# A change to a kernel

A Trainium2 kernel in Tile for eight cores. Each change is traced through the code before it is run; then its result is given, and at the end why.

## The inputs

From the reference program:

~~~python
kernel_name = 'mk_recurrent_d1_jaxref_r4_e8a0e9'
~~~

The reference program's inputs, by name, type and shape, before any split over the cores:

~~~text
L0_attn_x: bfloat16 [16, 512, 256]
L0_attn_w_in: bfloat16 [768, 256]
L0_attn_b_in: bfloat16 [768]
L0_attn_w_out: bfloat16 [256, 256]
L0_attn_b_out: bfloat16 [256]
L0_ffn_gate_w: bfloat16 [8, 256]
L0_ffn_w_gate: bfloat16 [8, 128, 256]
L0_ffn_w_up: bfloat16 [8, 128, 256]
L0_ffn_w_down: bfloat16 [8, 256, 128]
~~~

## The kernel

This version passes the check below.

~~~python
from concourse import mybir, masks, bass
from concourse.libnrt import get_dma_mask_from_physical, logical_to_physical_core_id, PhysicalAddress
CORE = ("core_a", "core_b", "hbm")
BF = mybir.dt.bfloat16
F32 = mybir.dt.float32
ALU = mybir.AluOpType
ACT = mybir.ActivationFunctionType
AX = mybir.AxisListType
SYNC = mybir.DependencyInfo(mybir.DependencyClass.Sync, mybir.DependencyReason.DATA)
FULL = 128 * 128
NT = 15
def input_shard_spec():
    return {"L0_attn_x": (CORE, None, None), "L0_ffn_w_gate": (CORE, None, None),
            "L0_ffn_w_up": (CORE, None, None), "L0_ffn_w_down": (CORE, None, None)}
def kernel(tc, ins, outs):
    nc = tc.nc
    x, out = ins["L0_attn_x"], outs[0]
    xv = x.rearrange("b (t p) d -> p (b t) d", p=128)
    ov = out.rearrange("(r b) (t p) d -> p r (b t) d", p=128, b=2)
    from contextlib import ExitStack
    with ExitStack() as es:
        const = es.enter_context(tc.sbuf_pool(name="const", bufs=1))
        work = es.enter_context(tc.sbuf_pool(name="work", bufs=2))
        ppool = es.enter_context(tc.sbuf_pool(name="pp", bufs=4))
        psA = es.enter_context(tc.psum_pool(name="psA", bufs=2))
        psB = es.enter_context(tc.psum_pool(name="psB", bufs=2))
        psM = es.enter_context(tc.psum_pool(name="psM", bufs=2))
        xs = const.tile([128, 8, 256], BF, name="xs")
        win_n = const.tile([128, 6, 256], BF, name="win_n")
        wiv = ins["L0_attn_w_in"].rearrange("(e p) d -> p e d", p=128)
        gw_n = const.tile([8, 256], BF, name="gw_n")
        we_n = const.tile([128, 6, 128], BF, name="we_n")
        wout_n = const.tile([128, 2, 256], BF, name="wout_n")
        bq_n = const.tile([128, 2], BF, name="bq_n")
        bv_n = const.tile([128, 2], BF, name="bv_n")
        bo_n = const.tile([1, 256], BF, name="bo_n")
        nc.sync.dma_start(out=xs[:, 0:2, :], in_=xv[:, 0:2, :])
        nc.scalar.dma_start(out=win_n[:, 0:4, :], in_=wiv[:, 0:4, :])
        nc.sync.dma_start(out=xs[:, 2:4, :], in_=xv[:, 2:4, :])
        nc.scalar.dma_start(out=bq_n[:], in_=ins["L0_attn_b_in"][0:256].rearrange("(e p) -> p e", p=128))
        nc.sync.dma_start(out=xs[:, 4:8, :], in_=xv[:, 4:8, :])
        nc.scalar.dma_start(out=gw_n[:], in_=ins["L0_ffn_gate_w"][:, :])
        nc.sync.dma_start(out=we_n[:, 0:2, :], in_=ins["L0_ffn_w_gate"].rearrange("o i (k d) -> i (o k) d", k=2))
        nc.scalar.dma_start(out=we_n[:, 2:4, :], in_=ins["L0_ffn_w_up"].rearrange("o i (k d) -> i (o k) d", k=2))
        nc.sync.dma_start(out=we_n[:, 4:6, :], in_=ins["L0_ffn_w_down"].rearrange("o (k p) i -> p (o k) i", p=128))
        nc.sync.dma_start(out=win_n[:, 4:6, :], in_=wiv[:, 4:6, :])
        nc.sync.dma_start(out=wout_n[:], in_=ins["L0_attn_w_out"].rearrange("(e p) d -> p e d", p=128))
        nc.sync.dma_start(out=bv_n[:], in_=ins["L0_attn_b_in"][512:768].rearrange("(e p) -> p e", p=128))
        nc.sync.dma_start(out=bo_n[:], in_=ins["L0_attn_b_out"].rearrange("(o d) -> o d", o=1))
        E = mybir.EngineType
        ms = es.enter_context(ExitStack())
        acts = ExitStack()
        acts.enter_context(tc.manual_schedule(engines={E.Activation}))
        hs = ExitStack()
        hs.enter_context(tc.manual_schedule(engines={E.DVE, E.Pool}))
        ident = const.tile([128, 128], BF, name="ident")
        masks.make_identity(nc, ident[:])
        shift = const.tile([128, 1], F32, name="shift")
        nc.vector.memset(shift[:], -64.0)
        mh = const.tile([128, 8], F32, name="mh")
        nc.vector.memset(mh[:], -0.5)
        ones = const.tile([128, 128], BF, name="ones")
        nc.vector.memset(ones[:], 1.0)
        mV = const.tile([128, 4], F32, name="mV")
        it = const.tile([128, 8], F32, name="it")
        nc.gpsimd.iota(it[:], [[1, 8]], base=-8, channel_multiplier=0, allow_small_or_imprecise_dtypes=True)
        pidx = const.tile([128, 1], mybir.dt.int32, name="pidx")
        nc.gpsimd.iota(pidx[:], [[0, 1]], base=0, channel_multiplier=1)
        hidx = const.tile([128, 1], mybir.dt.int32, name="hidx")
        nc.vector.tensor_scalar(hidx[:], pidx[:], 4, 3, ALU.logical_shift_right, ALU.bitwise_and)
        hf = const.tile([128, 1], F32, name="hf")
        nc.vector.tensor_copy(hf[:], hidx[:])
        for v in range(4):
            nc.vector.tensor_scalar(mV[:, v:v + 1], hf[:], float(v), None, ALU.is_equal)
        keep = const.tile([128, 2, 128], BF, name="keep")
        nc.gpsimd.affine_select(keep[:, 0, :], ones[:], pattern=[[1, 128]], compare_op=ALU.is_ge, fill=0.0, base=0, channel_multiplier=-1)
        nc.gpsimd.affine_select(keep[:, 1, :], ones[:], pattern=[[-1, 128]], compare_op=ALU.is_ge, fill=0.0, base=0, channel_multiplier=1)
        utri = const.tile([128, 128], BF, name="utri")
        nc.gpsimd.affine_select(utri[:], ones[:], pattern=[[1, 128]], compare_op=ALU.is_gt, fill=0.0, base=0, channel_multiplier=-1)
        k128 = const.tile([128, 8], F32, name="k128")
        nc.gpsimd.iota(k128[:], [[128, 8]], base=0, channel_multiplier=0, allow_small_or_imprecise_dtypes=True)
        jidx = const.tile([128, NT], F32, name="jidx")
        nc.gpsimd.iota(jidx[:], [[1, NT]], base=0, channel_multiplier=0, allow_small_or_imprecise_dtypes=True)
        ltri = const.tile([128, 8, 8], F32, name="ltri")
        nc.gpsimd.memset(ltri[:], 1.0)
        nc.gpsimd.affine_select(ltri[:], ltri[:], pattern=[[1, 8], [-1, 8]], compare_op=ALU.is_gt, fill=0.0, base=0, channel_multiplier=0)
        xd = nc.dram_tensor("xd", [NT * 128, 256], BF)
        yd = nc.dram_tensor("yd", [NT * 128, 256], BF)
        zt = const.tile([128, 256], BF, name="zt")
        nc.gpsimd.memset(zt[:], 0.0)
        def zero_xd():
            nc.gpsimd.dma_start(out=xd.rearrange("(j p) d -> p j d", p=128), in_=zt[:].unsqueeze(1).to_broadcast([128, NT, 256]))
        front = [0]
        def wtile(shape, dt):
            front[0] += 1
            if front[0] % 2 and ("moe" not in stored or "moe_done" in stored):
                return psM.tile(shape, dt, tag="w", name="wm")
            return psB.tile(shape, dt, tag="w", name="wb")
        stored = {}
        deferred = []
        def defer(f):
            if slots[0]:
                deferred.append(f)
            else:
                f()
        slots = [False]
        def evac(dst, src):
            nc.vector.tensor_copy(dst, src)
        stats = const.tile([128, 8, 6], F32, name="stats")
        mv = const.tile([128, 8, 2], F32, name="mv")
        rstd = const.tile([128, 8], F32, name="rstd")
        ve = const.tile([128, 8], F32, name="ve")
        xn = const.tile([128, 8, 256], BF, name="xn")
        xT = const.tile([128, 2, 8, 128], BF, name="xT")
        xnT = const.tile([128, 2, 8, 128], BF, name="xnT")
        def tposes(dst, src, p, copy):
            ps = wtile([128, 2, 2, 128], BF)
            for j in range(2):
                for dk in range(2):
                    nc.tensor.transpose(ps[:, dk, j, :], src[:, 2 * p + j, dk * 128:(dk + 1) * 128], ident[:])
            if copy is evac:
                evac(dst[:, :, 2 * p:2 * p + 2, :], ps[:])
            else:
                defer(lambda: copy(dst[:, :, 2 * p:2 * p + 2, :], ps[:]))
        def bn(p):
            for t in range(2 * p, 2 * p + 2):
                nc.vector.bn_stats(stats[:, t, :], xs[:, t, :])
        def agg(p):
            ts = slice(2 * p, 2 * p + 2)
            for t in range(2 * p, 2 * p + 2):
                nc.vector.bn_aggr(mv[:, t, :], stats[:, t, :])
            nc.vector.tensor_scalar(ve[:, ts], mv[:, ts, 1], 1e-5, None, ALU.add)
            nc.gpsimd.tensor_tensor(rstd[:, ts], ve[:, ts], mh[:, ts], ALU.pow)
        normed = set()
        def normalise(p):
            if p in normed:
                return
            normed.add(p)
            for t in range(2 * p, 2 * p + 2):
                nc.vector.tensor_scalar(xn[:, t, :], xs[:, t, :], mv[:, t, 0:1], rstd[:, t:t + 1], ALU.subtract, ALU.mult)
        def norm(p):
            normalise(p)
            tposes(xnT, xn, p, nc.scalar.copy if p < 2 else evac)
        def norm_w(t):
            if t in (4, 6):
                normalise(t // 2)
            xweight(t)
        winT = const.tile([128, 2, 6, 128], BF, name="winT")
        woT = const.tile([128, 2, 2, 128], BF, name="woT")
        bq = const.tile([128, 2], F32, name="bq")
        qT = const.tile([128, 2, 1024], BF, name="qT")
        kX = const.tile([128, 4, 2, 1024], BF, name="kX")
        v1 = const.tile([128, 8, 16, 17], BF, name="v1")
        co = const.tile([128, 256], BF, name="co")
        def win_qk():
            ps = wtile([128, 2, 4, 128], BF)
            for e in (0, 2, 1, 3):
                for dk in range(2):
                    nc.tensor.transpose(ps[:, dk, e, :], win_n[:, e, dk * 128:(dk + 1) * 128], ident[:])
            nc.scalar.copy(winT[:, :, 0:4, :], ps[:])
        def win_vo():
            ps = wtile([128, 2, 4, 128], BF)
            for e in range(2):
                for dk in range(2):
                    nc.tensor.transpose(ps[:, dk, e, :], win_n[:, 4 + e, dk * 128:(dk + 1) * 128], ident[:])
                    nc.tensor.transpose(ps[:, dk, 2 + e, :], wout_n[:, e, dk * 128:(dk + 1) * 128], ident[:])
            evac(winT[:, :, 4:6, :], ps[:, :, 0:2, :])
            evac(woT[:], ps[:, :, 2:4, :])
        kfull = const.tile([128, 2, 1024], BF, name="kfull")
        def kproj(p, et):
            sl = slice(256 * p, 256 * p + 256)
            ps = wtile([128, 256], F32)
            for dk in range(2):
                nc.tensor.matmul(ps[:], winT[:, dk, 2 + et, :], xnT[:, dk, 2 * p:2 * p + 2, :], start=dk == 0, stop=dk == 1)
            def out(copy):
                copy(kfull[:, et, sl], ps[:])
                for v in range(4):
                    nc.vector.tensor_scalar(kX[:, v, et, sl], kfull[:, et, sl], mV[:, v:v + 1], None, ALU.mult)
            if p < 2:
                defer(lambda: out(nc.scalar.copy))
            else:
                out(nc.vector.tensor_copy)
        def qproj(p, et):
            sl = slice(256 * p, 256 * p + 256)
            pq = wtile([128, 256], F32)
            for dk in range(2):
                nc.tensor.matmul(pq[:], winT[:, dk, et, :], xnT[:, dk, 2 * p:2 * p + 2, :], start=dk == 0, stop=dk == 1)
            if p < 2:
                defer(lambda: nc.scalar.activation(qT[:, et, sl], pq[:], ACT.Identity, bias=bq[:, et:et + 1]))
            else:
                nc.vector.tensor_scalar(qT[:, et, sl], pq[:], bq[:, et:et + 1], None, ALU.add)
        def qk(p, et):
            kproj(p, et)
            qproj(p, et)
        def vproj(p):
            t = 2 * p
            ps = wtile([128, 2, 256], F32)
            for j in range(2):
                for dk in range(2):
                    nc.tensor.matmul(ps[:, j, :], xnT[:, dk, t + j, :], winT[:, dk, 4:6, :], start=dk == 0, stop=dk == 1)
            src = ps[:].rearrange("p j (h c) -> p j h c", c=16)
            evac(v1[:, t:t + 2, :, 0:16], src)
        def co_row():
            ps = wtile([1, 256], F32)
            for dk in range(2):
                nc.tensor.matmul(ps[:], bv_n[:, dk:dk + 1], woT[:, dk, :, :], start=dk == 0, stop=False)
            nc.tensor.matmul(ps[:], ones[0:1, 0:1], bo_n[:], start=False, stop=True)
            nc.vector.tensor_copy(co[0:1, :], ps[:])
        xw = const.tile([128, 8, 256], BF, name="xw")
        rw = const.tile([128, 8], F32, name="rw")
        slot = const.tile([128, 8], mybir.dt.uint32, name="slot")
        eid = const.tile([128, NT], mybir.dt.int32, name="eid")
        R8 = [128, 8, 8]
        gwT = const.tile([128, 2, 8], BF, name="gwT")
        def gw_t():
            psg = wtile([128, 2, 8], BF)
            for dk in range(2):
                nc.tensor.transpose(psg[:, dk, :], gw_n[:, dk * 128:(dk + 1) * 128], ident[0:8, 0:8])
            evac(gwT[:], psg[:])
        def routing():
            lg = wtile([128, 9, 8], F32)
            for t in range(8):
                for dk in range(2):
                    nc.tensor.matmul(lg[:, t, :], xT[:, dk, t, :], gwT[:, dk, :], start=dk == 0, stop=dk == 1)
            for dk in range(2):
                nc.tensor.matmul(lg[:, 8, :], ones[:], gwT[:, dk, :], start=dk == 0, stop=dk == 1)
            G = const.tile([128, 8], F32, name="G")
            nc.vector.tensor_copy(G[:], lg[:, 8, :])
            yield 0
            with tc.high_priority():
                L = const.tile(R8, F32, name="L")
                nc.vector.tensor_tensor(L[:], G[:].unsqueeze(1).to_broadcast(R8), mv[:, :, 0:1].to_broadcast(R8), ALU.mult)
                nc.vector.tensor_tensor(L[:], lg[:, 0:8, :], L[:], ALU.subtract)
                top = const.tile([128, 8], F32, name="top")
                nc.vector.tensor_reduce(top[:], L[:], AX.X, ALU.max)
                eq = const.tile(R8, F32, name="eq")
                nc.vector.tensor_tensor(eq[:], L[:], top[:].unsqueeze(2).to_broadcast(R8), ALU.is_equal)
                nc.vector.tensor_tensor(eq[:], eq[:], it[:].unsqueeze(1).to_broadcast(R8), ALU.mult)
                first = const.tile([128, 8], F32, name="first")
                nc.vector.tensor_reduce(first[:], eq[:], AX.X, ALU.min)
                oh = const.tile(R8, BF, name="oh")
                nc.vector.tensor_tensor(oh[:], it[:].unsqueeze(1).to_broadcast(R8), first[:].unsqueeze(2).to_broadcast(R8), ALU.is_equal)
                rk = wtile([128, 9, 8], F32)
                nc.tensor.matmul(rk[:, 0:8, :], utri[:], oh[:], start=True, stop=False, skip_group_check=True)
                for t in range(8):
                    if t == 0:
                        nc.tensor.matmul(rk[:, 8, :], ones[:], oh[:, 0, :], start=False, stop=False, skip_group_check=True)
                        nc.tensor.matmul(rk[:, 1:8, :], ones[:], oh[:, 0:1, :].to_broadcast([128, 7, 8]), start=False, stop=False, skip_group_check=True)
                    else:
                        nc.tensor.matmul(rk[:, t + 1:9, :], ones[:], oh[:, t:t + 1, :].to_broadcast([128, 8 - t, 8]), start=False, stop=t == 7, skip_group_check=True)
                z = const.tile([128, 8], F32, name="z")
                nc.vector.tensor_tensor(z[:], top[:], rstd[:], ALU.mult)
                tot = const.tile([128, 8], F32, name="tot")
                nc.vector.tensor_copy(tot[:], rk[:, 8, :])
                tmp = const.tile(R8, F32, name="tmp")
                nc.vector.tensor_tensor(tmp[:], tot[:].unsqueeze(2).to_broadcast(R8), k128[:].unsqueeze(1).to_broadcast(R8), ALU.is_gt)
                ce = const.tile([128, 8], F32, name="ce")
                nc.vector.tensor_reduce(ce[:], tmp[:], AX.X, ALU.add)
                nc.vector.tensor_tensor(tmp[:], ltri[:], ce[:].unsqueeze(1).to_broadcast(R8), ALU.mult)
                be = const.tile([128, 8], F32, name="be")
                nc.vector.tensor_reduce(be[:], tmp[:], AX.X, ALU.add)
                b128 = const.tile([128, 8], F32, name="b128")
                nc.vector.tensor_scalar(b128[:], be[:], 128.0, None, ALU.mult)
                tmp2 = const.tile(R8, F32, name="tmp2")
                nc.vector.tensor_tensor(tmp2[:], rk[:, 0:8, :], b128[:].unsqueeze(1).to_broadcast(R8), ALU.add)
                nc.vector.tensor_tensor(tmp2[:], tmp2[:], oh[:], ALU.mult)
                sf = const.tile([128, 8], F32, name="sf")
                nc.vector.tensor_reduce(sf[:], tmp2[:], AX.X, ALU.add)
                nc.vector.tensor_copy(slot[:], sf[:])
                nc.vector.tensor_tensor(be[:], be[:], ce[:], ALU.add)
                R15 = [128, NT, 8]
                tmp3 = const.tile(R15, F32, name="tmp3")
                nc.vector.tensor_tensor(tmp3[:], jidx[:].unsqueeze(2).to_broadcast(R15), be[:].unsqueeze(1).to_broadcast(R15), ALU.is_ge)
                ef = const.tile([128, NT], F32, name="ef")
                nc.vector.tensor_reduce(ef[:], tmp3[:], AX.X, ALU.add)
                nc.vector.tensor_scalar(eid[:], ef[:], 7.0, None, ALU.min)
            yield 3
            nc.scalar.activation(rw[:], z[:], ACT.Tanh, scale=0.5)
            nc.vector.tensor_scalar(rw[:], rw[:], 0.5, 0.5, ALU.mult, ALU.add)
        scat = []
        def xweight(t):
            nc.vector.tensor_scalar(xw[:, t, :], xn[:, t, :], rw[:, t:t + 1], None, ALU.mult)
        def scatter(t):
            i = nc.gpsimd.indirect_dma_start(out=xd[:, :], out_offset=bass.IndirectOffsetOnAxis(ap=slot[:, t:t + 1], axis=0), in_=xw[:, t, :], in_offset=None)
            for p in scat:
                tc.declare_no_dep(i.ins, p.ins.name, reason="slots are unique")
            scat.append(i)
        wmine = const.tile([128, 768], BF, name="wmine")
        wall = const.tile([128, 8, 768], BF, name="wall")
        def wexp():
            ps = wtile([128, 6, 128], BF)
            for i in range(6):
                nc.tensor.transpose(ps[:, i, :], we_n[:, i, :], ident[:])
            def share():
                evac(wmine[:].rearrange("p (i c) -> p i c", c=128), ps[:])
                with tc.collective(replica_groups=[list(range(8))], shared_outs=[wall[:]], sems=1) as cc:
                    cc.remote_dma_broadcast_einops(wall[:], wmine[:], remote_sem=cc.sems[0], repeat="R p f -> S p R f")
                    cc.wait_inc(cc.sems[0], 16, acquire=[wall[:]])
            share()
        xsrt = const.tile([128, NT, 256], BF, name="xsrt")
        ysil = const.tile([128, NT, 256], BF, name="ysil")
        gt = const.tile([128, 8, 256], BF, name="gt")
        groups = [(0, 4), (4, 8), (8, 12), (12, 15)]
        regs = {}
        def moe_load():
            for g0, g1 in groups:
                ld = nc.sync.dma_start(out=xsrt[:, g0:g1, :], in_=xd[g0 * 128:g1 * 128, :].rearrange("(j p) d -> p j d", p=128))
                for p in scat:
                    tc.add_manual_dep(ld.ins, p.ins.name, SYNC, reason="sorted rows")
            _, vals = nc.values_load_multi_w_load_instructions(eid[0:1, 0:NT], engines=[mybir.EngineType.PE], min_val=0, max_val=7,
                                                               skip_runtime_bounds_check_because="clamped to 0..7 above")
            for j in range(NT):
                regs[j] = vals[j]
        pairs = [(j, min(j + 2, NT)) for j in range(0, NT, 2)]
        live = {}
        def moe_t(p):
            g0, g1 = pairs[p]
            n = g1 - g0
            ps = psB.tile([128, 2, 2, 128], BF, tag="w", name="wt")
            for j in range(n):
                for dk in range(2):
                    nc.tensor.transpose(ps[:, dk, j, :], xsrt[:, g0 + j, dk * 128:(dk + 1) * 128], ident[:])
            xsT = live[p, "x"] = work.tile([128, 2, 2, 128], BF, tag="xsT", name="xsT")
            evac(xsT[:, :, 0:n, :], ps[:, :, 0:n, :])
        def moe_gu(p):
            g0, g1 = pairs[p]
            gu = live[p, "gu"] = psM.tile([128, 2, 2, 128], F32, tag="w", name="gu")
            xsT = live.pop((p, "x"))
            for j in range(g1 - g0):
                for i in range(2):
                    for dk in range(2):
                        o = 256 * i + 128 * dk
                        nc.tensor.matmul(gu[:, i, j, :], wall[:, bass.ds(regs[g0 + j], 1), o:o + 128], xsT[:, dk, j, :], start=dk == 0, stop=dk == 1)
        def moe_h(p):
            g0, g1 = pairs[p]
            n = g1 - g0
            gu = live.pop((p, "gu"))
            th = work.tile([128, 2, 128], F32, tag="th")
            nc.scalar.activation(th[:, 0:n, :], gu[:, 0, 0:n, :], ACT.Tanh, scale=0.5)
            hh = live[p, "h"] = work.tile([128, 2, 128], BF, tag="hh", bufs=3, name="hh")
            nc.vector.scalar_tensor_tensor(th[:, 0:n, :], th[:, 0:n, :], 1.0, gu[:, 0, 0:n, :], ALU.add, ALU.mult)
            nc.vector.tensor_tensor(hh[:, 0:n, :], th[:, 0:n, :], gu[:, 1, 0:n, :], ALU.mult)
        def moe_y(p):
            g0, g1 = pairs[p]
            hh = live.pop((p, "h"))
            yp = live[p, "y"] = psM.tile([128, 2, 256], F32, tag="w", name="yp")
            for j in range(g1 - g0):
                nc.tensor.matmul(yp[:, j, :], hh[:, j, :], wall[:, bass.ds(regs[g0 + j], 1), 512:768], start=True, stop=True)
        def moe_s(p):
            g0, g1 = pairs[p]
            n = g1 - g0
            yp = live.pop((p, "y"))
            ty = work.tile([128, 2, 256], F32, tag="ty")
            nc.scalar.activation(ty[:, 0:n, :], yp[:, 0:n, :], ACT.Tanh, scale=0.25)
            nc.vector.scalar_tensor_tensor(ysil[:, g0:g1, :], ty[:, 0:n, :], 1.0, yp[:, 0:n, :], ALU.add, ALU.mult)
            if p % 2:
                g0 -= 2
                nc.sync.dma_start(out=yd[g0 * 128:g1 * 128, :].rearrange("(j p) d -> p j d", p=128), in_=ysil[:, g0:g1, :])
        def moe_pipe():
            n = len(pairs)
            for k in range(2 * n + 5):
                for f, at in ((moe_s, 6), (moe_h, 3), (moe_y, 5), (moe_gu, 2), (moe_t, 0)):
                    if k >= at and (k - at) % 2 == 0 and (k - at) // 2 < n:
                        f((k - at) // 2)
                yield
        def gather(t):
            nc.gpsimd.indirect_dma_start(out=gt[:, t, :], out_offset=None, in_=yd[:, :], in_offset=bass.IndirectOffsetOnAxis(ap=slot[:, t:t + 1], axis=0))
        NCH = 8
        mine = const.tile([128, NCH, 256], BF, name="mine")
        recv = [const.tile([128, 8, 1, 256], BF, name=f"recv{i}") for i in range(NCH)]
        P = {}
        ops = [(b, kt, et, v) for b in range(2) for kt in range(4) for et in range(2) for v in range(4)]
        PS = {}
        def span(kt):
            return max(kt - 1, 0), min(kt + 2, 4)
        def score(i):
            b, kt, et, v = ops[i]
            g0, g1 = span(kt)
            n = (g1 - g0) * 128
            ps = PS[i] = psA.tile([128, 2, 512], F32, tag="s", name="s")
            for j in range(2):
                r = 64 * j
                nc.tensor.matmul(ps[:, j, 0:n], kX[r:r + 64, v, et, b * 512 + kt * 128:b * 512 + kt * 128 + 128],
                                 qT[r:r + 64, et, b * 512 + g0 * 128:b * 512 + g1 * 128], start=True, stop=True)
        def expo(i, on_dve):
            b, kt, et, v = ops[i]
            g0, g1 = span(kt)
            n = (g1 - g0) * 128
            if (b, kt) not in P:
                P[(b, kt)] = ppool.tile([128, 16, 384], BF, tag="P", name="P")
            Pt = P[(b, kt)]
            h0 = et * 8 + v
            off = (g0 - (kt - 1)) * 128
            nc.scalar.activation(Pt[:, h0:h0 + 5:4, off:off + n], PS.pop(i)[:, :, 0:n], ACT.Exp, bias=shift[:, 0:1], scale=0.25)
            if (b, kt, et) == (1, 3, 1):
                blk = Pt[:, h0:h0 + 5:4, 0:128]
                nc.vector.tensor_tensor(blk, blk, keep[:, 0:1, :].to_broadcast([128, 2, 128]), ALU.mult)
            elif v == 3:
                hs = slice(et * 8, et * 8 + 8)
                for side in range(2):
                    if kt == 3 * side:
                        continue
                    blk = Pt[:, hs, 256 * side:256 * side + 128]
                    if on_dve:
                        nc.vector.tensor_tensor(blk, blk, keep[:, side:side + 1, :].to_broadcast([128, 8, 128]), ALU.mult)
                    else:
                        sg = 2 * side - 1
                        nc.gpsimd.affine_select(blk, blk, pattern=[[0, 8], [-sg, 128]], compare_op=ALU.is_ge, fill=0.0, base=0, channel_multiplier=sg)
        sbuf_s = const.tile([128, 8, 256], F32, name="sbuf_s")
        ctxs = {}
        rds = const.tile([128, 8, 16], F32, name="rds")
        flags = const.tile([128, 8], F32, name="flags")
        def check_rows(cc):
            cl = work.tile([128, 8, 16], F32, tag="sg", name="cl")
            nc.vector.tensor_scalar(cl[:], rds[:], 1e-33, 1e31, ALU.max, ALU.min)
            nc.vector.tensor_tensor(cl[:], cl[:], rds[:], ALU.is_equal)
            cb = const.tile([128, 1], BF, name="cb")
            with nc.allow_low_precision(reason="counts up to 128"):
                nc.vector.tensor_reduce(cb[:], cl[:], AX.XY, ALU.add)
            pf = psB.tile([128, 1], F32, tag="w", name="pf")
            nc.tensor.matmul(pf[:], ones[:], cb[:], start=True, stop=True)
            fm = const.tile([128, 1], F32, name="fm")
            nc.vector.tensor_copy(fm[:], pf[:])
            cc.remote_dma_broadcast_einops(flags[:], fm[:], remote_sem=cc.sems[NCH], repeat="R p f -> S p (R f)")
            cc.wait_inc(cc.sems[NCH], 16, acquire=[flags[:]])
        def fallback():
            st = ppool.tile([128, 16, 384], BF, tag="P", name="st")
            kf, qf, vf, mf, xf = st[:, 0:8, :], st[:, 8, 0:256], st[:, 9:12, 0:272], st[:, 12, :], st[:, 13, 0:256]
            fb = ppool.tile([128, 16, 384], BF, tag="P", name="fb")
            mk = fb[:, 14:16, :].rearrange("p a b -> p (a b)")
            nc.vector.memset(mk[:, 128:512], 0.0)
            nc.vector.memset(mk[:, 0:128], -1e30)
            nc.vector.memset(mk[:, 512:640], -1e30)
            for d in (1, 3):
                sg = 2 - d
                nc.gpsimd.affine_select(mk[:, 128 * d:128 * d + 128], mk[:, 128 * d:128 * d + 128], pattern=[[sg, 128]],
                                        compare_op=ALU.is_ge, fill=-1e30, base=0, channel_multiplier=-sg)
            with tc.For_i(0, 2) as b, tc.For_i(0, 2) as half:
                for j2 in range(2):
                    tq = b * 4 + half * 2 + j2
                    k0 = b * 512 + half * 128
                    nc.vector.tensor_copy(qf.rearrange("p (e q) -> p e q", e=2), qT[:, :, bass.ds(b * 512 + half * 256 + j2 * 128, 128)])
                    nc.vector.tensor_copy(kf.rearrange("p (v e) k -> p v e k", e=2), kX[:, :, :, bass.ds(k0, 384)])
                    nc.vector.tensor_copy(vf, v1[:, bass.ds(b * 4 + half, 3), :, :].rearrange("p t h c -> p t (h c)"))
                    nc.vector.tensor_copy(mf, mk[:, bass.ds((2 - j2) * 128 - half * 128, 384)])
                    nc.vector.tensor_copy(xf.unsqueeze(1), xn[:, bass.ds(tq, 1), :])
                    cp = psM.tile([128, 16, 17], F32, tag="w", name="fcp")
                    for g in range(8):
                        et, v = g // 4, g % 4
                        ps = psA.tile([128, 2, 512], F32, tag="s", name="fs")
                        for j in range(2):
                            r = 64 * j
                            nc.tensor.matmul(ps[:, j, 0:384], qf[r:r + 64, et * 128:et * 128 + 128], kf[r:r + 64, 2 * v + et, :], start=True, stop=False)
                        for j in range(2):
                            nc.tensor.matmul(ps[:, j, 0:384], ident[:], mf, start=False, stop=True)
                        mx = work.tile([128, 2], F32, tag="rd", name="mx")
                        nc.vector.tensor_reduce(mx[:], ps[:, :, 0:384], AX.X, ALU.max)
                        nc.vector.tensor_scalar(mx[:], mx[:], -0.25, None, ALU.mult)
                        pq = fb[:, 4 * (g % 2):4 * (g % 2) + 2, :]
                        for j in range(2):
                            nc.scalar.activation(pq[:, j, :], ps[:, j, 0:384], ACT.Exp, bias=mx[:, j:j + 1], scale=0.25)
                        pt = psB.tile([128, 2, 3, 128], BF, tag="w", name="fpt")
                        pk = fb[:, 4 * (g % 2) + 2:4 * (g % 2) + 4, :]
                        for j in range(2):
                            for k in range(3):
                                nc.tensor.transpose(pt[:, j, k, :], pq[:, j, k * 128:(k + 1) * 128], ident[:])
                        nc.vector.tensor_copy(pk, pt[:].rearrange("p j k c -> p j (k c)"))
                        for j in range(2):
                            h = et * 8 + v + 4 * j
                            for k in range(3):
                                nc.tensor.matmul(cp[:, h, :], pk[:, j, k * 128:(k + 1) * 128], vf[:, k, 17 * h:17 * h + 17], start=k == 0, stop=k == 2)
                    rd = work.tile([128, 16], F32, tag="fr", name="fr")
                    nc.vector.reciprocal(rd[:], cp[:, :, 16])
                    ctx = work.tile([128, 16, 16], BF, tag="ctx", name="ctx")
                    nc.vector.tensor_tensor(ctx[:], cp[:, :, 0:16], rd[:].unsqueeze(2).to_broadcast([128, 16, 16]), ALU.mult)
                    cf = ctx[:].rearrange("p a b -> p (a b)")
                    pc = psB.tile([128, 2, 128], BF, tag="w", name="fpc")
                    for dk in range(2):
                        nc.tensor.transpose(pc[:, dk, :], cf[:, dk * 128:(dk + 1) * 128], ident[:])
                    cT = work.tile([128, 2, 128], BF, tag="cT")
                    nc.vector.tensor_copy(cT[:], pc[:])
                    po = psB.tile([128, 256], F32, tag="w", name="fpo")
                    nc.tensor.matmul(po[:], ident[:], xf, start=True, stop=False)
                    nc.tensor.matmul(po[:], ones[:], co[:], start=False, stop=False)
                    for dk in range(2):
                        nc.tensor.matmul(po[:], cT[:, dk, :], woT[:, dk, :, :], start=False, stop=dk == 1)
                    sg = work.tile([128, 1, 256], F32, tag="sg", name="fsg")
                    nc.vector.scalar_tensor_tensor(sg[:], po[:].unsqueeze(1), 0.25, gt[:, bass.ds(tq, 1), :], ALU.mult, ALU.mult)
                    nc.vector.tensor_tensor(mine[:, bass.ds(tq, 1), :], sg[:], xs[:, bass.ds(tq, 1), :], ALU.add)
            with tc.collective(replica_groups=[list(range(8))], shared_outs=[r[:] for r in recv], sems=NCH) as cc:
                for t in range(8):
                    send(cc, t)
        def weigh(t, cp):
            rd = rds[:, t, :]
            nc.vector.reciprocal(rd, cp[:, :, 16])
            ctx = ctxs[t] = work.tile([128, 16, 16], BF, tag="ctx", name="ctx")
            nc.vector.tensor_tensor(ctx[:], cp[:, :, 0:16], rd.unsqueeze(2).to_broadcast([128, 16, 16]), ALU.mult)
        def pv(t, cp, heads):
            b, qt = t // 4, t % 4
            kts = [k for k in (qt - 1, qt, qt + 1) if 0 <= k < 4]
            for h in heads:
                for k in kts:
                    o = (qt - (k - 1)) * 128
                    nc.tensor.matmul(cp[:, h, :], P[(b, k)][:, h, o:o + 128], v1[:, b * 4 + k, h, :], start=k == kts[0], stop=k == kts[-1])
        def finish_a(t):
            cp = wtile([128, 16, 17], F32)
            pv(t, cp, range(8))
            yield 0
            pv(t, cp, range(8, 16))
            weigh(t, cp)
            yield 1
        def out_bias(t, po):
            nc.tensor.matmul(po[:], ident[:], xn[:, t, :], start=True, stop=False)
            nc.tensor.matmul(po[:], ones[:], co[:], start=False, stop=False)
        def finish_b(t, po=None):
            cf = ctxs[t][:].rearrange("p a b -> p (a b)")
            ps = wtile([128, 2, 128], BF)
            for dk in range(2):
                nc.tensor.transpose(ps[:, dk, :], cf[:, dk * 128:(dk + 1) * 128], ident[:])
            cT = work.tile([128, 2, 128], BF, tag="cT")
            nc.vector.tensor_copy(cT[:], ps[:])
            yield 1
            if po is None:
                po = wtile([128, 256], F32)
                out_bias(t, po)
            for dk in range(2):
                nc.tensor.matmul(po[:], cT[:, dk, :], woT[:, dk, :, :], start=False, stop=dk == 1)
            if t < SPLIT and not (t in gathered and now[0] >= gathered[t] + 3):
                nc.vector.tensor_copy(sbuf_s[:, t, :], po[:])
                stored[t] = 1
            else:
                combine(t, po[:])
            yield
        done = {}
        gathered = {}
        def send(cc, i):
            (nc.scalar if i >= 6 else nc.sync).dma_start(out=ov[:, 0, i, :], in_=mine[:, i, :])
            for arm in tc.SwitchCoreId([mybir.EngineType.Pool, mybir.EngineType.SP]):
                rank = arm.logical % 8
                base = arm.logical - rank
                phys = [logical_to_physical_core_id(base + r, arm.node_id_4, trn_type="TRN2") for r in range(8)]
                if rank == 0:
                    cc.wait_entry_barrier(synchronizes=[recv[i][:]])
                    inc = sum(bin(get_dma_mask_from_physical(phys[r], phys[0])).count("1") for r in range(1, 8))
                    cc.wait_inc(cc.sems[i], inc, acquire=[recv[i][:]])
                    nc.sync.dma_start(out=ov[:, 1:8, i, :], in_=recv[i][:, 1:8, 0, :])
                else:
                    pa = PhysicalAddress.from_phys(phys[0], node_id=arm.node_id_4)
                    cc.remote_dma(recv[i][:, rank, :, :], mine[:, i:i + 1, :], remote_sem=cc.sems[i], pid=pa.pnc,
                                  routing_id=pa.rid, dma_engine_mask=get_dma_mask_from_physical(phys[rank], phys[0]))
        def combine(t, src):
            sg = work.tile([128, 256], F32, tag="sg")
            nc.vector.scalar_tensor_tensor(sg[:], src, 0.25, gt[:, t, :], ALU.mult, ALU.mult)
            nc.vector.tensor_tensor(mine[:, t, :], sg[:], xs[:, t, :], ALU.add)
            done[t] = now[0]
        SPLIT = 6
        now = [0]
        def one(cost, f, *a):
            f(*a)
            yield cost
        def both(t):
            yield from finish_a(t)
            yield from finish_b(t)
        with ms:
            r = routing()
            bn(0)
            agg(0)
            win_qk()
            bn(1)
            tposes(xT, xs, 0, nc.scalar.copy)
            norm(0)
            agg(1)
            tposes(xT, xs, 1, nc.scalar.copy)
            nc.gpsimd.tensor_copy(bq[:], bq_n[:])
            zero_xd()
            bn(2)
            agg(2)
            bn(3)
            agg(3)
            qk(0, 0)
            gw_t()
            normalise(1)
            tposes(xT, xs, 2, nc.scalar.copy)
            tposes(xT, xs, 3, nc.scalar.copy)
            nc.gpsimd.memset(v1[:, :, :, 16:17], 1.0)
            nc.gpsimd.memset(co[:], 0.0)
            score(0)
            score(1)
            next(r)
            hs.close()
            acts.close()
            def route():
                yield from r
            state = dict(routed=None, loaded=None, moe=None)
            sent = []
            def route_then_note():
                yield from route()
                state["routed"] = now[0]
            def moe_all():
                stored["moe"] = 1
                yield from moe_pipe()
                state["moe"] = now[0]
                stored["moe_done"] = 1
            def piece(f, *a):
                f(*a)
                yield 0
            def pieces(*fs):
                for f in fs:
                    f[0](*f[1:])
                    yield 0
            bg = [(0, route_then_note()), (0, pieces((kproj, 0, 1), (qproj, 0, 1), (norm, 1), (kproj, 1, 0), (qproj, 1, 0), (kproj, 1, 1), (qproj, 1, 1), (wexp,), (win_vo,), (vproj, 0), (vproj, 1), (co_row,), (norm, 2), (norm, 3), (kproj, 2, 0), (qproj, 2, 0), (qproj, 3, 0)))]
            bg += [(18, both(0)), (0, pieces((kproj, 2, 1), (qproj, 2, 1), (qproj, 3, 1), (kproj, 3, 0), (kproj, 3, 1))),
                   (26, both(1)), (0, pieces((vproj, 2), (vproj, 3))), (34, both(2)), (34, both(3)), (50, both(4)), (57, both(5))]
            moe_q = [(0, moe_all())]
            class Chains:
                def __init__(self, queue, width):
                    self.queue, self.width, self.active = queue, width, []
                def step(self, i):
                    while True:
                        while len(self.active) < self.width and self.queue and self.queue[0][0] <= i:
                            self.active.append([i, self.queue.pop(0)[1]])
                        for c in self.active:
                            if c[0] <= i:
                                break
                        else:
                            return False
                        self.active.remove(c)
                        self.active.append(c)
                        try:
                            c[0] = i + 1 + (next(c[1]) or 0)
                            return True
                        except StopIteration:
                            self.active.remove(c)
                def left(self):
                    return bool(self.queue or self.active)
            bgs, moes = Chains(bg, 2), Chains(moe_q, 1)
            cc = None
            slots[0] = True
            for i in range(64):
                now[0] = i
                expo(i, (state["routed"] is not None and state["loaded"] is None) or (state["moe"] is not None and i < state["moe"] + 14) or i >= 56)
                for f in deferred:
                    f()
                deferred.clear()
                if i + 2 < 64:
                    score(i + 2)
                if state["routed"] is not None and i > state["routed"] and len(scat) < 8:
                    norm_w(len(scat))
                    scatter(len(scat))
                    if len(scat) == 8:
                        moe_load()
                        state["loaded"] = i
                elif state["moe"] is not None and i > state["moe"] and len(gathered) < 8:
                    t = len(gathered)
                    gather(t)
                    gathered[t] = i
                if state["loaded"] is not None and i >= state["loaded"] + 8:
                    moes.step(i)
                bgs.step(i)
                if i < 8:
                    bgs.step(i)
                for t in range(SPLIT):
                    if t in stored and t not in done and t in gathered and i >= gathered[t] + 5:
                        combine(t, sbuf_s[:, t, :])
                        break
                if i == 61:
                    cps = {t: wtile([128, 16, 17], F32) for t in (7, 6)}
                    pv(7, cps[7], range(8))
                if i == 62:
                    pv(6, cps[6], range(8))
                if cc is None and state["loaded"] is not None:
                    cc = ms.enter_context(tc.collective(replica_groups=[list(range(8))], shared_outs=[r[:] for r in recv] + [flags[:]], sems=NCH + 1))
                for t in range(8):
                    if t in done and t not in sent and i >= done[t] + 4:
                        send(cc, t)
                        sent.append(t)
                        break
            i = 64
            while moes.left():
                moes.step(i)
                i += 1
            for t in range(len(gathered), 8):
                gather(t)
            while bgs.left():
                bgs.step(i)
                i += 1
            for t in range(SPLIT):
                if t not in done:
                    combine(t, sbuf_s[:, t, :])
            for t in range(6):
                if t not in sent:
                    send(cc, t)
            last = (8, 12, 9, 13, 10, 14, 11, 15)
            fin = {}
            for t in (7, 6):
                pv(t, cps[t], last)
                po = wtile([128, 256], F32)
                out_bias(t, po)
                fin[t] = finish_b(t, po=po)
                weigh(t, cps[t])
                for _ in fin[t]:
                    pass
            send(cc, 7)
            check_rows(cc)
            send(cc, 6)
        low = const.tile([1, 1], F32, name="low")
        nc.vector.tensor_reduce(low[:], flags[0:1, :], AX.X, ALU.min)
        good = const.tile([1, 1], mybir.dt.int32, name="good")
        nc.vector.tensor_copy(good[:], low[:])
        count = nc.values_load(good[0:1, 0:1], min_val=0, max_val=128 * 128, skip_runtime_bounds_check_because="a count of 128 x 128 rows")
        with tc.If(count < FULL):
            fallback()
~~~

## The check

Each version is built for the chip and then run in the instruction-level simulator with its race detector on. The run must end, and the outputs must be finite and agree with the reference within bounds. A version can fail by a data race, a semaphore race, a deadlock, NaN or inf, wrong values, a read of memory that it has not written, or a refusal by the build. The simulator fills memory that was never written with NaN and refuses most reads of bytes that still belong to an earlier tile. Tile gives a tile its slot at its first write; tiles of one tag take their slots in the order in which the code first writes them, while other ready work may be reordered; a deadlock over slots is found when the kernel is built.

## Change 1, to the kernel above

~~~diff
--- before.py
+++ after.py
@@ -417,6 +417,7 @@
             cb = const.tile([128, 1], BF, name="cb")
             with nc.allow_low_precision(reason="counts up to 128"):
                 nc.vector.tensor_reduce(cb[:], cl[:], AX.XY, ALU.add)
+            yield
             pf = psB.tile([128, 1], F32, tag="w", name="pf")
             nc.tensor.matmul(pf[:], ones[:], cb[:], start=True, stop=True)
             fm = const.tile([128, 1], F32, name="fm")
@@ -691,22 +692,29 @@
                 if t not in sent:
                     send(cc, t)
             last = (8, 12, 9, 13, 10, 14, 11, 15)
-            fin = {}
-            for t in (7, 6):
-                pv(t, cps[t], last)
-                po = wtile([128, 256], F32)
-                out_bias(t, po)
-                fin[t] = finish_b(t, po=po)
-                weigh(t, cps[t])
-                for _ in fin[t]:
+            with tc.manual_schedule(engines={E.DVE, E.PE}):
+                po = {t: wtile([128, 256], F32) for t in (7, 6)}
+                fin = {t: finish_b(t, po=po[t]) for t in (7, 6)}
+                chk = check_rows(cc)
+                pv(7, cps[7], last)
+                weigh(7, cps[7])
+                out_bias(7, po[7])
+                pv(6, cps[6], last)
+                next(fin[7])
+                weigh(6, cps[6])
+                out_bias(6, po[6])
+                next(fin[7])
+                send(cc, 7)
+                next(fin[6])
+                next(chk)
+                next(fin[6])
+                for _ in chk:
                     pass
-            send(cc, 7)
-            check_rows(cc)
-            send(cc, 6)
+                send(cc, 6)
         low = const.tile([1, 1], F32, name="low")
         nc.vector.tensor_reduce(low[:], flags[0:1, :], AX.X, ALU.min)
         good = const.tile([1, 1], mybir.dt.int32, name="good")
         nc.vector.tensor_copy(good[:], low[:])
         count = nc.values_load(good[0:1, 0:1], min_val=0, max_val=128 * 128, skip_runtime_bounds_check_because="a count of 128 x 128 rows")
-        with tc.If(count < FULL):
+        with tc.If(count < FULL, preferred_fallthrough_block=False):
             fallback()
~~~

### Trace

1. The diff, hunk by hunk.
- `check_rows` gains a bare `yield` between the `cb` reduce and the first use of `pf` (psB, tag "w"), so it becomes a generator.
- The tail loop over t = 7, 6 becomes one hand-ordered sequence under `tc.manual_schedule(engines={E.DVE, E.PE})`. It touches `cps`, two `po` tiles taken up front by `wtile`, the `ps` tiles inside `finish_b`, `ctx`, `cT`, `sg`, `cl`, `pf`, and the sends on sems[7], sems[6] and sems[NCH].
- `tc.If` receives `preferred_fallthrough_block=False`.

2. Generators. `chk = check_rows(cc)` runs nothing. `next(chk)` runs the `cl` and `cb` part, and `for _ in chk` runs the matmul, the copy and the broadcast. `fin[t]` reaches `yield 1` after the `cT` copy. Its second `next` performs the matmuls and `combine`, then stops at the bare `yield`. No StopIteration escapes, and the code after that last yield is empty. `rds` has rows 7 and 6 from the two `weigh` calls before `next(chk)`. That part is sound.

3. PSUM capacity. psA holds two [128, 2, 512] F32 tiles, 4 KiB per partition each, so four banks. psB and psM hold two one-bank slots each under tag "w". The Trainium skill gives eight 2 KiB banks, so all are in use and neither "w" tag can have a third live tile. The new code holds both `cps` tiles and takes two `po` tiles plus a `ps`. Which pool does each come from?

4. `wtile` alternates by `front[0] % 2`, with psM barred only while MoE is running. The end of MoE must be dated first. The route chain takes its step at i=0 and yields 3, so its next step is at i=4, which sets `routed` = 4. Scatters run at i=5..12, so `loaded` = 12. MoE steps start at i=20. There are `2 * n + 5` = 21 yields with n = 8, so the generator ends at i=41 and sets "moe_done". From i=42 each `wtile` call alternates strictly between the pools.

5. The calls near the end, from `Chains.step`. The first list of 17 pieces runs at i=0..16. `both(0)` and the second list start at 18 and share one step per trip. `both(1)` and the third list follow, ending near 36. `both(2)` and `both(3)` take about ten steps and are gone before 50. `both(4)` steps at 50, 51, 53, 55 and ends at 56. `both(5)` begins at 57.
- i=57: `cp` by `wtile`; yields 0, next at 58.
- i=58: second half and `weigh`; yields 1, next at 60.
- i=60: `ps` by `wtile`, `cT` copy; yields 1, next at 62.
- i=61: nothing in that chain; `cps = {t: wtile(...) for t in (7, 6)}` takes two tiles.
- i=62: `po = wtile([128, 256], F32)` for t=5, matmuls, `combine`.
- i=63: the chain ends.

Gathers run at i=42..49, so `combine(5)` is immediate at 62.

6. Number the calls from `cps[7]` = n. Then `cps[6]` = n+1 and po5 = n+2. In the new tail, `po[7]` = n+3, `po[6]` = n+4, ps7 = n+5 and ps6 = n+6. Call P the pool of even offsets and Q the pool of odd offsets.
- P: `cps[7]`, po5, `po[6]`, ps6.
- Q: `cps[6]`, `po[7]`, ps7.

Whether P is psM or psB does not alter the grouping. After the loop no `wtile` call comes before the tail: MoE and the background chains are empty, and `gather`, `combine` and `send` take none.

7. Slot life in Q, in written order. `cps[6]` is first written at i=62 by `pv(6, cps[6], range(8))`. `out_bias(7, po[7])` first writes `po[7]` and takes the other slot. `pv(6, cps[6], last)` adds to `cps[6]`. Then `next(fin[7])` writes ps7 with `nc.tensor.transpose(ps[:, dk, :], ...)` and needs a slot in Q. Who frees one?
- `po[7]` is last read by `combine(7)` in the second `next(fin[7])`, which needs cT7, which is copied from ps7.
- `cps[6]` is last read by `weigh(6, cps[6])`, written after the first `next(fin[7])`.

8. Can `weigh(6)` run early on DVE and free the slot? The first `next(fin[7])` places `nc.vector.tensor_copy(cT[:], ps[:])` on DVE before it. The new block names DVE and PE in `manual_schedule`, so DVE follows the written order. That copy waits for the ps7 transposes on PE, the transposes wait for a Q slot, and the slot waits for `weigh(6)` behind the copy. Each edge is present: a closed cycle. The exact definition of `manual_schedule` is not printed. If it did not fix order, `weigh(6)` could move ahead, since its inputs come only from `cps[6]`. Its use here for a hand-interleaved sequence points to fixed order.

9. Does the earlier loop meet the same cycle? There `po` for 7 is n+3 in Q and ps7 is n+4 in P, where po5 and `cps[7]` have been released by `combine(5)` and `weigh(7)`. Then `po` for 6 is n+5 in Q and waits for `combine(7)`, which comes earlier. No cycle, so taking both `po` tiles first is what shifts ps7 into Q.

10. Remaining places. P would be fine: ps6 at n+6 follows `weigh(7)`, which frees `cps[7]`. `pf` comes after both `combine` calls, so a psB slot is free by then. Tag "sg" has `sg7`, `cl` and `sg6`, each used up before the third needs its slot. For `preferred_fallthrough_block`, the Trainium skill does not say anything; the printed lines only suggest a branch layout choice.

11. Weighing. The cycle among the ps7 transposes, the `cT` copy and `weigh(6)` follows from fixed call numbers and does not depend on timing. It would be met when slots are assigned at build, before any value is computed. The forecast is a deadlock over PSUM slots. The remaining doubt lies in how strictly the manual block fixes the order on DVE.

Verdict before the run: it deadlocks (chance of passing: 9 in 100).

### Result

The version deadlocked.

~~~text
concourse.bass_interp.DeadlockException: Deadlock detected!
Tile wb_5418 (needed by I-5419, InstMatmult from kernel.py::520) is waiting for a slot of tag 'w' of pool 'psB' (bufs=2); all of that tag's slots are held by wb_4674, wb_5371.
If the tiles on a line above must be live at the same time, raise bufs= for their tag or give some of them another tag.
Core 0, ins I-5420, InstMatmult from kernel.py::520 deadlocked waiting for instruction I-5419, InstMatmult from kernel.py::520 to start in instruction I-5420
Core 0, ins I-5422, InstTensorCopy from kernel.py::522 deadlocked waiting for instruction I-5420, InstMatmult from kernel.py::520 to complete in instruction I-5422
Core 0, ins I-5422, InstTensorCopy from kernel.py::522 deadlocked waiting for instruction I-5419, InstMatmult from kernel.py::520 to complete in instruction I-5422
Core 0, ins I-5423, InstReciprocal from kernel.py::496 deadlocked waiting for instruction I-5422, InstTensorCopy from kernel.py::522 to start in instruction I-5423
Core 0, ins I-5425, InstTensorTensor from kernel.py::498 deadlocked waiting for instruction I-5423, InstReciprocal from kernel.py::496 to complete in instruction I-5425
Core 0, ins I-5426, InstMatmult from kernel.py::514 deadlocked waiting for instruction I-5420, InstMatmult from kernel.py::520 to start in instruction I-5426
Core 0, ins I-5427, InstMatmult from kernel.py::515 deadlocked waiting for instruction I-5426, InstMatmult from kernel.py::514 to start in instruction I-5427
Core 0, ins I-5428, InstMatmult from kernel.py::528 deadlocked waiting for instruction I-5422, InstTensorCopy from kernel.py::522 to complete in instruction I-5428
Core 0, ins I-5428, InstMatmult from kernel.py::528 deadlocked waiting for instruction I-5427, InstMatmult from kernel.py::515 to start in instruction I-5428
Core 0, ins I-5429, InstMatmult from kernel.py::528 deadlocked waiting for instruction I-5422
~~~

## Trying a fix

Steps 6 to 8 found it: Q is psB, wb_5418 is ps7 (line 520), wb_4674 is `cps[6]`, wb_5371 is `po[7]`. The message's last line is cut. Taking `po[6]` first moves `po[7]` to psM; psB then writes ps7 before `po[6]`.

~~~diff
--- before.py
+++ after.py
@@ -694,5 +694,5 @@
             last = (8, 12, 9, 13, 10, 14, 11, 15)
             with tc.manual_schedule(engines={E.DVE, E.PE}):
-                po = {t: wtile([128, 256], F32) for t in (7, 6)}
+                po = {t: wtile([128, 256], F32) for t in (6, 7)}
                 fin = {t: finish_b(t, po=po[t]) for t in (7, 6)}
                 chk = check_rows(cc)
~~~

In psB the first writes become `cps[6]`, ps7, `po[6]`, `pf`; `weigh(6, cps[6])` frees a slot before `out_bias(6, po[6])`. In psM `po[7]` and ps6 follow `combine(5)` and `weigh(7, cps[7])`. Each needed release is written earlier, with at most two tiles live per pool. The count of `wtile` calls is unchanged. What remains is a fault the deadlock hid, such as the sends inside the manual block. Chance of passing: 88 in 100.

The patched version passed the check.

The pass confirms that swapping the two `wtile` calls breaks the cycle, and that the sends inside the manual block hid no fault that the check finds; the patched version was not run on a chip. The patch cures the fault for the check. It only changes which tiles share a pool's slots and gives up nothing of the change, though it still rests on the parity of `front[0]`. The branch flag was not tested alone.

## Why change 1 failed

The rule comes from the message and the code: a tile that needs a third slot waits for a release, and it deadlocks where every release that could serve it stands behind the tile's own write or read. Before the change, the loop called `wtile` for one `po` and then for the `ps` of `finish_b(7)`. That `ps` fell in psM, where `weigh(7)` and `combine(5)` came before it.

On a chip. The build stops while the instructions are being ordered, so no program exists and nothing reaches a chip.

The trace in hindsight. The forecast was right, and by the true cause. Steps 6 to 8 decided it.

Step 5 has two loose counts. "ending near 36" is wrong: the chain of `both(1)` ends at i=33. "about ten steps" for `both(2)` and `both(3)` is eight, at i=34 to 41. Neither changes the pool grouping.

Step 8 rested on a guess that the manual block fixes DVE order. The message's line on the reciprocal of `weigh(6)`, which waits for the `cT` copy to start, settles it. Which parity fell in psB was left open, and the message settles that too. No second fault was named, and the patched version showed none.

To carry over. When a hand-ordered sequence takes PSUM tiles earlier from an alternating helper, number every later call again and check that each tile that needs a slot beyond the pool's count can get one from a release that does not depend on that tile's own write or read.
